# A change to a kernel

A Trainium2 kernel in Tile for eight cores. Each change is traced through the code before it is run; then its result is given, and at the end why.

## The inputs

From the reference program:

~~~python
kernel_name = 'mk_flamingo_gated_d1_seqx_r8_330a80'
~~~

The reference program's inputs, by name, type and shape, before any split over the cores:

~~~text
x: bfloat16 [8, 128, 128]
ctx_1024: bfloat16 [8, 128, 128]
g_xattn: bfloat16 [1]
g_ffn: bfloat16 [1]
L0_xattn_Wq: bfloat16 [128, 128]
L0_xattn_Wk: bfloat16 [128, 128]
L0_xattn_Wv: bfloat16 [128, 128]
L0_xattn_Wo: bfloat16 [128, 128]
L0_ffn_ln_gamma: bfloat16 [128]
L0_ffn_ln_beta: bfloat16 [128]
L0_ffn_router_w: bfloat16 [8, 128]
L0_ffn_gate_up_w: bfloat16 [8, 768, 128]
L0_ffn_down_w: bfloat16 [8, 128, 384]
L0_ffn_shared_gate_up_w: bfloat16 [256, 128]
L0_ffn_shared_down_w: bfloat16 [128, 128]
~~~

## The kernel

This version passes the check below.

~~~python
import concourse.bass as bass
import concourse.tile as tile
from concourse import mybir
from concourse.libnrt import (
    PhysicalAddress,
    get_dma_mask_from_physical,
    logical_to_physical_core_id,
)
F32 = mybir.dt.float32
F32R = mybir.dt.float32r
BF16 = mybir.dt.bfloat16
U32 = mybir.dt.uint32
ACT = mybir.ActivationFunctionType
ALU = mybir.AluOpType
AX = mybir.AxisListType
B = 8
S = 128
D = 128
E = 8
EPS = 1e-5
NEG = -1e9
SCALE = 8 ** -0.5
FOLD = float((1.0 + EPS) ** -0.5)
def input_shard_spec():
    return {
        "x": (("core_a", "core_b", "hbm"), None, None),
        "ctx_1024": (("core_a", "core_b", "hbm"), None, None),
    }
def kernel(tc: tile.TileContext, ins: dict, outs: list) -> None:
    nc = tc.nc
    out = outs[0]
    s, g, sp = nc.scalar, nc.gpsimd, nc.sync
    with tc.sbuf_pool(name="cst", bufs=1) as cst, tc.psum_pool(name="ps", bufs=1) as ps:
        def bank(tag, shape, dt, name):
            return ps.tile(shape, dt, name=name, tag=tag)
        def sb(shape, dt, name):
            return cst.tile(shape, dt, name=name)
        GROUPS = ((1, 2, 3, 4), (5, 6, 7))
        recv = [sb([32 * len(rs), 512], BF16, f"recv{i}") for i, rs in enumerate(GROUPS)]
        mine = sb([128, 128], BF16, "mine")
        with tc.manual_schedule():
            _compute(tc, ins, nc, bank, sb, mine)
        arrived = [tc.alloc_semaphore(f"arrived{i}") for i in range(2)]
        gathered = [tc.alloc_semaphore(f"gathered{i}") for i in range(2)]
        sent = tc.alloc_semaphore("sent")
        with tc.tile_critical(done={(gathered[0], 1): [recv[0]], (gathered[1], 1): [recv[1], mine]}):
            for arm in g.switch_core_id(n=128):
                rank = arm.logical % 8
                root = PhysicalAddress.from_phys(
                    logical_to_physical_core_id(arm.logical - rank, arm.node_id_4), arm.pa.node_id)
                total = [0, 0]
                for i, rs in enumerate(GROUPS):
                    for k, r in enumerate(rs):
                        src = PhysicalAddress.from_phys(
                            logical_to_physical_core_id(arm.logical - rank + r, arm.node_id_4), arm.pa.node_id)
                        m = get_dma_mask_from_physical(src.phys, root.phys)
                        total[i] += 4 * m.bit_count()
                        if r == rank:
                            for a in range(4):
                                g.remote_dma(
                                    recv[i][32 * k:32 * k + 32, 128 * a:128 * a + 128], mine[32 * a:32 * a + 32, :],
                                    remote_sem=arrived[i], local_sem=sent,
                                    pid=root.pnc, routing_id=root.rid, dma_engine_mask=m)
                            for t, sem in zip(recv, gathered):
                                g.memset(t[:].bitcast(F32), 0.0).then_inc(sem, 1)
                            g.wait_ge(sent, 4 * m.bit_count())
                if rank == 0:
                    for i in range(2):
                        g.wait_ge(arrived[i], total[i])
                        g.nop().then_inc(gathered[i], 1)
        s.dma_start(out=out[0].rearrange("(p a) d -> a p d", a=4), in_=mine[:])
        for i, rs in enumerate(GROUPS):
            sp.dma_start(out=out[rs[0]:rs[-1] + 1].rearrange("r (p a) d -> (r p) (a d)", a=4), in_=recv[i][:])
def _compute(tc, ins, nc, bank, sb, mine):
    v, s, g, pe, sp = nc.vector, nc.scalar, nc.gpsimd, nc.tensor, nc.sync
    x_sb = sb([128, 128], BF16, "x_sb")
    ctx_sb = sb([128, 128], BF16, "ctx_sb")
    wq = sb([128, 128], BF16, "wq")
    wk_ = sb([128, 128], BF16, "wk_")
    wv = sb([128, 128], BF16, "wv")
    wo = sb([128, 128], BF16, "wo")
    rw = sb([8, 128], BF16, "rw")
    vecs = sb([128, 4], BF16, "vecs")
    gb = sb([128, 128], BF16, "gb")
    brow = sb([1, 128], BF16, "brow")
    sp.dma_start(out=x_sb[:], in_=ins["x"][0])
    s.dma_start(out=ctx_sb[:], in_=ins["ctx_1024"][0])
    s.preload_act_table_set("natural_log_exp_and_others")
    s.dma_start(out=rw[:], in_=ins["L0_ffn_router_w"][:, :])
    sp.dma_start(out=wk_[:], in_=ins["L0_xattn_Wk"][:, :])
    sp.dma_start(out=wv[:], in_=ins["L0_xattn_Wv"][:, :])
    with nc.allow_non_contiguous_dma(reason="per-partition vectors"):
        sp.dma_start(out=vecs[:, 0:1], in_=ins["L0_ffn_ln_gamma"][:].unsqueeze(1))
    dif = sb([128, 128], F32, "dif")
    g.iota(dif[:], pattern=[[1, 128]], base=0, channel_multiplier=-1, allow_small_or_imprecise_dtypes=True)
    g.dma_start(out=wq[:], in_=ins["L0_xattn_Wq"][:, :])
    with nc.allow_non_contiguous_dma(reason="per-partition vectors"):
        g.dma_start(out=vecs[:, 2:3], in_=ins["g_xattn"][:].partition_broadcast(128))
        g.dma_start(out=vecs[:, 3:4], in_=ins["g_ffn"][:].partition_broadcast(128))
        g.dma_start(out=wo[:], in_=ins["L0_xattn_Wo"][:, :])
        g.dma_start(out=vecs[:, 1:2], in_=ins["L0_ffn_ln_beta"][:].unsqueeze(1))
        g.dma_start(out=gb[:], in_=ins["L0_ffn_ln_gamma"][:].partition_broadcast(128))
        g.dma_start(out=brow[:], in_=ins["L0_ffn_ln_beta"][:].unsqueeze(0))
    guT = sb([128, 1, 6144], BF16, "guT")
    sguT = sb([128, 1, 256], BF16, "sguT")
    dnT = sb([128, 3, 1024], BF16, "dnT")
    sdnT = sb([128, 1, 128], BF16, "sdnT")
    gu = ins["L0_ffn_gate_up_w"][:, :, :].rearrange("e f d -> (e f) d")
    dn = ins["L0_ffn_down_w"][:, :, :].rearrange("e d f -> (e d) f")
    for kind, i in (("h", 0), ("g", 0), ("d", 0), ("g", 1), ("g", 2), ("g", 3), ("s", 0), ("d", 1)):
        if kind == "g":
            sp.dma_start_transpose(out=guT[:, :, 1536 * i:1536 * i + 1536], in_=gu[1536 * i:1536 * i + 1536, :])
        elif kind == "d":
            sp.dma_start_transpose(out=dnT[:, :, 512 * i:512 * i + 512], in_=dn[512 * i:512 * i + 512, :])
        elif kind == "h":
            sp.dma_start_transpose(out=sguT[:], in_=ins["L0_ffn_shared_gate_up_w"][:, :])
        else:
            sp.dma_start_transpose(out=sdnT[:], in_=ins["L0_ffn_shared_down_w"][:, :])
    epst = sb([128, 1], F32, "epst")
    ident = sb([128, 128], BF16, "ident")
    neg_ident = sb([128, 128], BF16, "neg_ident")
    perm = sb([128, 128], BF16, "perm")
    mask_qk = sb([128, 128], BF16, "mask_qk")
    mask_kq = sb([128, 128], BF16, "mask_kq")
    sel = sb([128, 4], F32, "sel")
    vf = sb([128, 4, 4, 8], F32, "vf")
    vxp = sb([128, 2, 4, 160], BF16, "vxp")
    ones_e = sb([128, 4, 32], BF16, "ones_e")
    ones_r = sb([1, 128], BF16, "ones_r")
    oner = sb([1, 128], F32, "oner")
    epsr = sb([1, 1], F32, "epsr")
    identr = sb([128, 128], F32R, "identr")
    gbf = sb([128, 128], F32, "gbf")
    xw = sb([128, 144], F32R, "xw")
    v.memset(epst[:], EPS)
    v.memset(ones_r[:], 1.0)
    v.memset(oner[:], 1.0)
    v.memset(epsr[:], (128.0 * EPS * EPS / (1.0 + EPS)) ** 0.5)
    dif_p = dif[:].rearrange("k (p a) -> k a p", a=4)
    v.tensor_scalar(
        out=perm[:].rearrange("k (a p) -> k a p", a=4), in0=dif_p, scalar1=0.0, scalar2=None, op0=ALU.is_equal)
    v.tensor_scalar(out=mask_qk[:], in0=dif[:], scalar1=0.0, scalar2=NEG, op0=ALU.is_gt, op1=ALU.mult)
    v.tensor_scalar(out=ident[:], in0=dif[:], scalar1=0.0, scalar2=None, op0=ALU.is_equal)
    v.tensor_scalar(
        out=mask_kq[:].rearrange("k (a p) -> k a p", a=4), in0=dif_p, scalar1=0.0, scalar2=NEG,
        op0=ALU.is_lt, op1=ALU.mult)
    v.tensor_scalar(out=neg_ident[:], in0=ident[:], scalar1=-1.0, scalar2=None, op0=ALU.mult)
    v.tensor_scalar(out=xw[:, 0:128], in0=ident[:], scalar1=-1.0 / 128, scalar2=None, op0=ALU.add)
    v.tensor_reduce(
        out=sel[:].unsqueeze(2), in_=ident[:].rearrange("p (g j c) -> p j g c", g=4, j=4),
        axis=AX.XY, op=ALU.max)
    v.memset(ones_e[:], 0.0)
    for b in range(4):
        v.memset(ones_e[:, b, 8 * b:8 * b + 8], 1.0)
    v.memset(vxp[:, :, :, 0:128], 0.0)
    io = sb([128, 8], F32, "io")
    g.iota(io[:], pattern=[[1, 8]], base=0, channel_multiplier=0, allow_small_or_imprecise_dtypes=True)
    g.tensor_copy(out=identr[:], in_=ident[:])
    g.remote_dma_hostgen_rebase()
    sps = []
    for gi in range(4):
        t = bank(f"A{gi}", [128, 4, 128], F32, f"sps{gi}")
        pe.matmul(t[:], lhsT=perm[:], rhs=mask_qk[:].unsqueeze(1).to_broadcast([128, 4, 128]), start=True, stop=False)
        sps.append(t)
    stp = {}
    ST_BANK = {0: "B0", 1: "B2", 2: "B3", 3: "B1"}
    def st_bank(gi):
        stp[gi] = bank(ST_BANK[gi], [128, 4, 128], F32, f"stp{gi}")
    def st_mask(gi, j0=0, j1=4):
        pe.matmul(
            stp[gi][:, j0:j1, :], lhsT=ident[:],
            rhs=mask_kq[:].unsqueeze(1).to_broadcast([128, j1 - j0, 128]), start=j0 == 0, stop=False)
    def keep_warm(t, n):
        for _ in range(n):
            pe.matmul(t[:, 0, :], lhsT=ident[:], rhs=mask_qk[:], start=True, stop=True)
    pcw = bank("B0", [128, 2, 128], BF16, "pcw")
    pwq = bank("B1", [128, 128], BF16, "pwq")
    pxn = bank("B2", [128, 128], F32, "pxn")
    pk = bank("B3", [128, 4, 128], F32, "pk")
    st = sb([128, 6], F32, "st")
    mv = sb([128, 2], F32, "mv")
    rstd = sb([128, 1], F32, "rstd")
    xn = sb([128, 128], BF16, "xn")
    cT = sb([128, 2, 128], BF16, "cT")
    wqT = sb([128, 128], BF16, "wqT")
    wvT = sb([128, 128], BF16, "wvT")
    wo_p = sb([128, 128], F32R, "wo_p")
    ow = sb([128, 392], F32R, "ow")
    vecf = sb([128, 2], F32, "vecf")
    rwT = sb([128, 8], F32R, "rwT")
    rwTg = sb([128, 8], F32R, "rwTg")
    betb = sb([128, 128], F32R, "betb")
    xnT = sb([128, 128], BF16, "xnT")
    kx = sb([128, 4, 128], BF16, "kx")
    qT = sb([128, 128], BF16, "qT")
    tg = sb([128, 2], F32, "tg")
    v.bn_stats(out=st[:], in_=x_sb[:])
    v.bn_aggr(out=mv[:], in_=st[:])
    s.activation(out=rstd[:], in_=mv[:, 1:2], func=ACT.Ln, bias=epst[:])
    s.activation(out=rstd[:], in_=rstd[:], func=ACT.Exp, scale=-0.5)
    v.tensor_scalar(out=xn[:], in0=x_sb[:], scalar1=mv[:, 0:1], scalar2=rstd[:], op0=ALU.subtract, op1=ALU.mult)
    pe.transpose(pcw[:, 0, :], ctx_sb[:], ident[:])
    keep_warm(pk, 1)
    pe.transpose(pcw[:, 1, :], wk_[:], ident[:])
    s.copy(out=cT[:], in_=pcw[:])
    keep_warm(pk, 1)
    pe.transpose(pwq[:], wq[:], ident[:])
    s.copy(out=wqT[:], in_=pwq[:])
    keep_warm(pk, 2)
    prw = bank("B0", [128, 8], F32, "prw")
    pe.matmul(prw[:], lhsT=rw[:], rhs=ident[0:8, 0:8], start=True, stop=True)
    s.copy(out=rwT[:], in_=prw[:])
    pe.matmul(pxn[:], lhsT=xn[:], rhs=perm[:], start=True, stop=True)
    pe.matmul(pk[:, 0, :], lhsT=cT[:, 1, :], rhs=cT[:, 0, :], start=True, stop=True)
    s.copy(out=xnT[:], in_=pxn[:])
    v.tensor_tensor(
        out=kx[:],
        in0=pk[:, 0, :].unsqueeze(1).to_broadcast([128, 4, 128]),
        in1=sel[:].unsqueeze(2).to_broadcast([128, 4, 128]),
        op=ALU.mult,
    )
    pwv = bank("B1", [128, 128], BF16, "pwv")
    pe.transpose(pwv[:], wv[:], ident[:])
    s.copy(out=wvT[:], in_=pwv[:])
    st_bank(0)
    st_mask(0, 0, 3)
    pq = bank("B2", [128, 128], F32, "pq")
    pe.matmul(pq[:], lhsT=wqT[:], rhs=xnT[:], start=True, stop=True)
    st_mask(0, 3, 4)
    st_bank(3)
    st_mask(3, 0, 3)
    s.activation(out=tg[:], in_=vecs[:, 2:4], func=ACT.Exp, scale=2.0)
    s.copy(out=qT[:], in_=pq[:])
    v.tensor_scalar(out=tg[:], in0=tg[:], scalar1=1.0, scalar2=None, op0=ALU.add)
    v.reciprocal(out=tg[:], in_=tg[:])
    v.tensor_scalar(out=tg[:], in0=tg[:], scalar1=-2.0, scalar2=1.0, op0=ALU.mult, op1=ALU.add)
    v.tensor_scalar(
        out=wo_p[:].rearrange("p (j g c) -> p j g c", g=4, j=4),
        in0=wo[:].rearrange("p (g j c) -> p j g c", g=4, j=4), scalar1=tg[:, 0:1], scalar2=None, op0=ALU.mult)
    pv_ = bank("B3", [128, 128], F32, "pv_")
    pe.matmul(pv_[:], lhsT=cT[:, 0, :], rhs=wvT[:], start=True, stop=True)
    s.copy(out=vf[:], in_=pv_[:].rearrange("p (g j c) -> p j g c", g=4, j=4))
    vhi = vxp[:, 0].rearrange("p j (g c) -> p j g c", c=40)[:, :, :, 0:8]
    vlo = vxp[:, 1].rearrange("p j (g c) -> p j g c", c=40)[:, :, :, 0:8]
    g.tensor_copy(out=vecf[:], in_=vecs[:, 0:2])
    g.tensor_scalar(out=vecf[:, 0:1], in0=vecf[:, 0:1], scalar1=FOLD, scalar2=None, op0=ALU.mult)
    g.tensor_tensor(out=rwTg[:], in0=rwT[:], in1=vecf[:, 0:1].to_broadcast([128, 8]), op=ALU.mult)
    g.tensor_copy(out=betb[:], in_=vecf[:, 1:2].to_broadcast([128, 128]))
    g.tensor_copy(out=vhi, in_=vf[:])
    g.tensor_tensor(out=vlo, in0=vf[:], in1=vhi, op=ALU.subtract)
    mrow = sb([128, 16], BF16, "mrow")
    pT = sb([128, 16, 128], BF16, "pT")
    for gi in range(4):
        r = slice(32 * gi, 32 * gi + 32)
        pe.matmul(sps[gi][:], lhsT=qT[r, :], rhs=kx[r], start=False, stop=True, tile_position=(32 * gi, 0))
    st_mask(3, 3, 4)
    st_bank(1)
    st_mask(1)
    st_bank(2)
    st_mask(2)
    for j in range(4):
        for gi in range(4):
            r = slice(32 * gi, 32 * gi + 32)
            pe.matmul(
                stp[gi][:, j, :], lhsT=kx[r, j, :], rhs=qT[r, :], start=False, stop=False,
                tile_position=(32 * gi, 0))
    HALVES = {gi: [(0, 4)] for gi in range(4)}
    for gi in range(4):
        for j0, j1 in HALVES[gi]:
            v.tensor_reduce(
                out=mrow[:, 4 * gi + j0:4 * gi + j1], in_=sps[gi][:, j0:j1, :], axis=AX.X, op=ALU.max)
    def sub_max_pe(gi, j0=0, j1=4):
        for j in range(j0, j1):
            h = 4 * gi + j
            pe.matmul(
                stp[gi][:, j, :], lhsT=mrow[:, h:h + 1].to_broadcast([128, 128]), rhs=neg_ident[:],
                start=False, stop=j == 3)
    def sub_max_act(gi, j0=0, j1=4):
        s.activation(
            out=pT[:, 4 * gi + j0:4 * gi + j1, :], in_=stp[gi][:, j0:j1, :], func=ACT.Exp, scale=SCALE)
    def sub_max(gi):
        for half in HALVES[gi]:
            sub_max_pe(gi, *half)
            sub_max_act(gi, *half)
    den = bank("A1", [128, 128], F32, "den")
    num = bank("A2", [128, 128], F32, "num")
    acc = bank("A3", [128, 128], F32, "acc")
    def pv(gi):
        for part in range(3):
            for j in range(4):
                r = slice(32 * j, 32 * j + 32)
                p = pT[:, 4 * gi + j, :]
                if part == 0:
                    pe.matmul(
                        den[r, :], lhsT=ones_e[:, gi, :], rhs=p, start=gi == 0, stop=gi == 3,
                        tile_position=(0, 32 * j))
                else:
                    pe.matmul(
                        num[r, :], lhsT=vxp[:, part - 1, j, 32 * gi:32 * gi + 32], rhs=p,
                        start=gi == 0 and part == 1, stop=gi == 3 and part == 2, tile_position=(0, 32 * j))
    htg = sb([128, 2], F32, "htg")
    sub_max_pe(0)
    pwc = bank("A0", [128, 16], F32, "pwc")
    pe.matmul(pwc[:, 0:8], lhsT=xw[:, 0:128], rhs=rwTg[:], start=True, stop=True)
    pe.matmul(pwc[:, 8:16], lhsT=betb[:], rhs=rwT[:], start=True, stop=True)
    sub_max_act(0)
    s.copy(out=xw[:, 128:144], in_=pwc[:])
    g.tensor_scalar(out=htg[:], in0=tg[:, 1:2].to_broadcast([128, 2]), scalar1=0.5, scalar2=None, op0=ALU.mult)
    g.tensor_scalar(out=gbf[:], in0=gb[:], scalar1=FOLD, scalar2=None, op0=ALU.mult)
    sub_max(1)
    sub_max(2)
    pwo = bank("A0", [128, 392], F32, "pwo")
    pe.matmul(pwo[:, 0:136], lhsT=wo_p[:], rhs=xw[:, 0:136], start=True, stop=True)
    pe.matmul(pwo[:, 136:264], lhsT=x_sb[:], rhs=perm[:], start=True, stop=True)
    pe.matmul(pwo[:, 264:392], lhsT=wo_p[:], rhs=identr[:], start=True, stop=True)
    sub_max(3)
    pv(0)
    pv(1)
    pv(2)
    s.copy(out=ow[:, 0:264], in_=pwo[:, 0:264])
    warm = bank("B0", [128, 4, 128], F32, "warm")
    pv(3)
    x1v = bank("B2", [128, 129], F32, "x1v")
    x1 = bank("B1", [128, 136], F32, "x1")
    pe.matmul(acc[:], lhsT=perm[:], rhs=x_sb[:], start=True, stop=False)
    pe.matmul(x1v[:, 128:129], lhsT=oner[:], rhs=epsr[:], start=True, stop=False)
    pe.matmul(x1v[:, 0:128], lhsT=ow[:, 136:264], rhs=xw[:, 0:128], start=False, stop=False)
    pe.matmul(x1[:], lhsT=ow[:, 136:264], rhs=xw[:, 0:136], start=True, stop=False)
    keep_warm(warm, 5)
    oT = sb([128, 128], F32R, "oT")
    oTb = sb([128, 128], BF16, "oTb")
    owb = sb([128, 128], BF16, "owb")
    g.tensor_copy(out=owb[:], in_=ow[:, 0:128])
    lden = sb([128, 128], F32, "lden")
    rden = sb([128, 128], F32, "rden")
    s.activation(out=lden[:], in_=den[:], func=ACT.Ln)
    s.activation(out=rden[:], in_=lden[:], func=ACT.Exp, scale=-1.0)
    v.tensor_tensor(out=oTb[:], in0=num[:], in1=rden[:], op=ALU.mult)
    v.tensor_tensor(out=oT[:], in0=num[:], in1=rden[:], op=ALU.mult)
    s.copy(out=ow[:, 264:392], in_=pwo[:, 264:392])
    sq = sb([128, 129], F32, "sq")
    var = sb([128, 1], F32, "var")
    rs = sb([128, 1], F32, "rs")
    xg = sb([128, 128], BF16, "xg")
    drs = sb([128, 128], BF16, "drs")
    lg = sb([128, 8], F32, "lg")
    mx = sb([128, 8], F32, "mx")
    nT = sb([128, 128], BF16, "nT")
    sdnS = sb([128, 128], BF16, "sdnS")
    pn = bank("A2", [128, 128], F32, "pn")
    pe.matmul(x1v[:, 0:128], lhsT=oTb[:], rhs=owb[:], start=False, stop=True)
    s.activation(out=sq[:], in_=x1v[:], func=ACT.Square, accum_out=var[:])
    pe.matmul(x1[:], lhsT=oT[:], rhs=ow[:, 0:136], start=False, stop=True)
    v.tensor_tensor(out=xg[:], in0=x1[:, 0:128], in1=gbf[:], op=ALU.mult)
    pe.matmul(acc[:], lhsT=oT[:], rhs=ow[:, 264:392], start=False, stop=False)
    pe.matmul(pn[:], lhsT=brow[:], rhs=ones_r[:], start=True, stop=False)
    s.activation(out=rs[:], in_=var[:], func=ACT.Ln, scale=1.0 / 128)
    s.activation(out=rs[:], in_=rs[:], func=ACT.Exp, scale=-0.5)
    s.preload_act_table_set("silu_and_others")
    keep_warm(warm, 8)
    v.tensor_scalar(out=drs[:], in0=ident[:], scalar1=rs[:], scalar2=None, op0=ALU.mult)
    pe.matmul(pn[:], lhsT=xg[:], rhs=drs[:], start=False, stop=True)
    v.scalar_tensor_tensor(
        out=lg[:], in0=x1[:, 128:136], scalar=rs[:], in1=xw[:, 136:144], op0=ALU.mult, op1=ALU.add)
    v.max(out=mx[:], in_=lg[:])
    v.tensor_copy(out=nT[:], in_=pn[:])
    order = [(e, b) for e in range(6) for b in range(3)] + [(6, b) for b in range(3)] + [(8, 0)] + [(7, b) for b in range(3)]
    steps, at = [], 0
    for n in (2, 4, 4, 4, 4, 4, 3):
        steps.append(order[at:at + n])
        at += n
    last = {e: max(i for i, st_ in enumerate(steps) for x in st_ if x[0] == e) for e in range(9)}
    ypa = bank("A1", [128, 4, 128], F32, "ypa")
    gps, ups, hs, sgs, ybf = {}, {}, {}, {}, {}
    dc = sb([128, 6, 128], BF16, "dc")
    comb = sb([128, 8], F32, "comb")
    comw = sb([128, 1], BF16, "comw")
    cbb = sb([128, 128], BF16, "cbb")
    nTw = sb([128, 128], BF16, "nTw")
    def proj(i, half):
        if i >= len(steps):
            return
        n = len(steps[i])
        tag = ("B2", "B1", "A0")[i % 3] if half == 0 else ("B3", "B0", "A2", "B3", "B0", "B1", "B3")[i]
        t = bank(tag, [128, n, 128], F32, f"gu{half}_{i}")
        for k, (e, b) in enumerate(steps[i]):
            if e == 8:
                w = sguT[:, 0, 128 * half:128 * half + 128]
            else:
                c0 = e * 768 + half * 384 + b * 128
                w = guT[:, 0, c0:c0 + 128]
            rhs = nTw[:] if half and e == 7 else nT[:]
            pe.matmul(t[:, k, :], lhsT=w, rhs=rhs, start=True, stop=True)
        (ups if half else gps)[i] = t
    def silu(i):
        if i >= len(steps):
            return
        sgs[i] = sb([128, len(steps[i]), 128], F32, f"sg{i}")
        s.activation(out=sgs[i][:], in_=gps[i][:], func=ACT.Silu)
    def hmul(i):
        hs[i] = sb([128, len(steps[i]), 128], BF16, f"h{i}")
        v.tensor_tensor(out=hs[i][:], in0=ups[i][:], in1=sgs[i][:], op=ALU.mult)
    yps = {0: ypa}
    SLOT = {0: (0, 0), 1: (0, 1), 2: (1, 0), 3: (1, 1), 4: (0, 2), 5: (2, 0), 6: (1, 2)}
    def yslot(e):
        b, k = SLOT[e]
        return yps[b][:, k, :]
    def down(i, stop=False):
        n = len(steps[i])
        for k, (e, b) in enumerate(steps[i]):
            if e >= 7:
                w = sdnS[:] if e == 8 else dnT[:, b, e * 128:e * 128 + 128]
                pe.matmul(acc[:], lhsT=hs[i][:, k, :], rhs=w, start=False, stop=stop and k == n - 1)
            else:
                pe.matmul(
                    yslot(e), lhsT=hs[i][:, k, :], rhs=dnT[:, b, e * 128:e * 128 + 128], start=b == 0, stop=b == 2)
    def yevac(e, n=2):
        b, k = SLOT[e]
        t = sb([128, n, 128], BF16, f"y{e}")
        s.copy(out=t[:], in_=yps[b][:, k:k + n, :])
        for i in range(n):
            ybf[e + i] = t[:, i, :]
    def accum(e):
        pe.matmul(acc[:], lhsT=dc[:, e, :], rhs=ybf[e], start=False, stop=False)
    proj(0, 0)
    proj(1, 0)
    proj(0, 1)
    proj(1, 1)
    ix = sb([128, 8], U32, "ix")
    nb = sb([128, 1], F32, "nb")
    th = sb([128, 8], F32, "th")
    dn_ = sb([128, 8], F32, "dn_")
    ex = sb([128, 8], F32, "ex")
    zs = sb([128, 1], F32, "zs")
    cc = sb([128, 1], F32, "cc")
    u = sb([128, 1], F32, "u")
    ixf = sb([128, 2], F32, "ixf")
    ca = sb([128, 8], F32, "ca")
    cb = sb([128, 8], F32, "cb")
    ms = sb([128, 8], F32, "ms")
    md = sb([128, 8], F32, "md")
    v.tensor_scalar(out=nb[:], in0=mx[:, 0:1], scalar1=-0.5, scalar2=None, op0=ALU.mult)
    v.max_index(out=ix[:], in_max=mx[:], in_values=lg[:])
    s.activation(out=th[:], in_=mx[:], func=ACT.Tanh, scale=0.5, bias=nb[:])
    silu(0)
    v.tensor_scalar(out=dn_[:], in0=th[:], scalar1=-1.0, scalar2=1.0, op0=ALU.mult, op1=ALU.add)
    v.reciprocal(out=dn_[:], in_=dn_[:])
    proj(2, 0)
    silu(1)
    g.tensor_copy(out=ixf[:], in_=ix[:, 0:2])
    g.tensor_scalar(out=ca[:], in0=io[:], scalar1=ixf[:, 0:1], scalar2=htg[:, 0:1], op0=ALU.is_equal, op1=ALU.mult)
    g.tensor_scalar(out=cb[:], in0=io[:], scalar1=ixf[:, 1:2], scalar2=htg[:, 0:1], op0=ALU.is_equal, op1=ALU.mult)
    g.tensor_tensor(out=ms[:], in0=ca[:], in1=cb[:], op=ALU.add)
    g.tensor_tensor(out=md[:], in0=ca[:], in1=cb[:], op=ALU.subtract)
    hmul(0)
    v.scalar_tensor_tensor(out=ex[:], in0=th[:], scalar=1.0, in1=dn_[:], op0=ALU.add, op1=ALU.mult, accum_out=zs[:])
    g.tensor_scalar(out=cc[:], in0=ex[:, 1:2], scalar1=-0.5, scalar2=0.5, op0=ALU.mult, op1=ALU.add)
    g.tensor_tensor(out=sdnS[:], in0=sdnT[:, 0, :], in1=tg[:, 1:2].to_broadcast([128, 128]), op=ALU.mult)
    v.reciprocal(out=zs[:], in_=zs[:])
    proj(3, 0)
    proj(2, 1)
    silu(2)
    hmul(1)
    s.activation(out=u[:], in_=cc[:], func=ACT.Tanh, scale=zs[:])
    v.scalar_tensor_tensor(out=comb[:], in0=md[:], scalar=u[:], in1=ms[:], op0=ALU.mult, op1=ALU.add)
    proj(3, 1)
    down(0)
    proj(4, 0)
    silu(3)
    hmul(2)
    g.tensor_copy(out=comw[:], in_=comb[:, 7:8])
    def diag(e):
        g.tensor_tensor(
            out=dc[:, e:e + 2, :], in0=ident[:].unsqueeze(1).to_broadcast([128, 2, 128]),
            in1=comb[:, e:e + 2].unsqueeze(2).to_broadcast([128, 2, 128]), op=ALU.mult)
    diag(0)
    proj(5, 0)
    proj(4, 1)
    pcb = bank("B2", [128, 128], F32, "pcb")
    pe.matmul(pcb[:], lhsT=comw[:].to_broadcast([128, 128]), rhs=ident[:], start=True, stop=True)
    down(1)
    silu(4)
    s.copy(out=cbb[:], in_=pcb[:])
    g.tensor_tensor(out=nTw[:], in0=nT[:], in1=cbb[:], op=ALU.mult)
    diag(2)
    diag(4)
    hmul(3)
    silu(5)
    yevac(0)
    yps[1] = bank("A2", [128, 4, 128], F32, "ypb")
    down(2)
    proj(5, 1)
    proj(6, 0)
    proj(6, 1)
    hmul(4)
    down(3)
    silu(6)
    hmul(5)
    yevac(2)
    yps[2] = bank("A0", [128, 1, 128], F32, "yp5")
    down(4)
    accum(0)
    accum(1)
    hmul(6)
    yevac(4, 1)
    yevac(5, 1)
    down(5)
    accum(2)
    accum(3)
    y6 = sb([128, 128], F32, "y6")
    v.tensor_scalar(out=y6[:], in0=yslot(6), scalar1=comb[:, 6:7], scalar2=None, op0=ALU.mult)
    accum(4)
    accum(5)
    down(6, stop=True)
    v.tensor_tensor(out=mine[:], in0=y6[:], in1=acc[:], op=ALU.add)
~~~

## The check

Each version is built for the chip and then run in the instruction-level simulator with its race detector on. The run must end, and the outputs must be finite and agree with the reference within bounds. A version can fail by a data race, a semaphore race, a deadlock, NaN or inf, wrong values, a read of memory that it has not written, or a refusal by the build. The simulator fills memory that was never written with NaN and refuses most reads of bytes that still belong to an earlier tile. Tile gives a tile its slot at its first write; tiles of one tag take their slots in the order in which the code first writes them, while other ready work may be reordered; a deadlock over slots is found when the kernel is built.

## Change 1, to the kernel above

~~~diff
--- before.py
+++ after.py
@@ -86,7 +86,6 @@
     sp.dma_start(out=x_sb[:], in_=ins["x"][0])
     s.dma_start(out=ctx_sb[:], in_=ins["ctx_1024"][0])
     s.preload_act_table_set("natural_log_exp_and_others")
-    s.dma_start(out=rw[:], in_=ins["L0_ffn_router_w"][:, :])
     sp.dma_start(out=wk_[:], in_=ins["L0_xattn_Wk"][:, :])
     sp.dma_start(out=wv[:], in_=ins["L0_xattn_Wv"][:, :])
     with nc.allow_non_contiguous_dma(reason="per-partition vectors"):
@@ -94,6 +93,7 @@
     dif = sb([128, 128], F32, "dif")
     g.iota(dif[:], pattern=[[1, 128]], base=0, channel_multiplier=-1, allow_small_or_imprecise_dtypes=True)
     g.dma_start(out=wq[:], in_=ins["L0_xattn_Wq"][:, :])
+    g.dma_start(out=rw[:], in_=ins["L0_ffn_router_w"][:, :])
     with nc.allow_non_contiguous_dma(reason="per-partition vectors"):
         g.dma_start(out=vecs[:, 2:3], in_=ins["g_xattn"][:].partition_broadcast(128))
         g.dma_start(out=vecs[:, 3:4], in_=ins["g_ffn"][:].partition_broadcast(128))
@@ -152,7 +152,6 @@
     v.memset(ones_e[:], 0.0)
     for b in range(4):
         v.memset(ones_e[:, b, 8 * b:8 * b + 8], 1.0)
-    v.memset(vxp[:, :, :, 0:128], 0.0)
     io = sb([128, 8], F32, "io")
     g.iota(io[:], pattern=[[1, 8]], base=0, channel_multiplier=0, allow_small_or_imprecise_dtypes=True)
     g.tensor_copy(out=identr[:], in_=ident[:])
@@ -173,9 +172,9 @@
     def keep_warm(t, n):
         for _ in range(n):
             pe.matmul(t[:, 0, :], lhsT=ident[:], rhs=mask_qk[:], start=True, stop=True)
-    pcw = bank("B0", [128, 2, 128], BF16, "pcw")
+    pc = bank("B0", [128, 128], BF16, "pc")
+    pw = bank("B2", [128, 128], BF16, "pw")
     pwq = bank("B1", [128, 128], BF16, "pwq")
-    pxn = bank("B2", [128, 128], F32, "pxn")
     pk = bank("B3", [128, 4, 128], F32, "pk")
     st = sb([128, 6], F32, "st")
     mv = sb([128, 2], F32, "mv")
@@ -198,21 +197,22 @@
     v.bn_aggr(out=mv[:], in_=st[:])
     s.activation(out=rstd[:], in_=mv[:, 1:2], func=ACT.Ln, bias=epst[:])
     s.activation(out=rstd[:], in_=rstd[:], func=ACT.Exp, scale=-0.5)
+    v.tensor_copy(out=cT[:, 0, :], in_=pc[:])
     v.tensor_scalar(out=xn[:], in0=x_sb[:], scalar1=mv[:, 0:1], scalar2=rstd[:], op0=ALU.subtract, op1=ALU.mult)
-    pe.transpose(pcw[:, 0, :], ctx_sb[:], ident[:])
+    pe.transpose(pc[:], ctx_sb[:], ident[:])
     keep_warm(pk, 1)
-    pe.transpose(pcw[:, 1, :], wk_[:], ident[:])
-    s.copy(out=cT[:], in_=pcw[:])
-    keep_warm(pk, 1)
+    pe.transpose(pw[:], wk_[:], ident[:])
+    s.copy(out=cT[:, 1, :], in_=pw[:])
     pe.transpose(pwq[:], wq[:], ident[:])
     s.copy(out=wqT[:], in_=pwq[:])
-    keep_warm(pk, 2)
-    prw = bank("B0", [128, 8], F32, "prw")
+    keep_warm(pk, 3)
+    pe.matmul(pk[:, 0, :], lhsT=cT[:, 1, :], rhs=cT[:, 0, :], start=True, stop=True)
+    pxn = bank("B0", [128, 128], F32, "pxn")
+    pe.matmul(pxn[:], lhsT=xn[:], rhs=perm[:], start=True, stop=True)
+    s.copy(out=xnT[:], in_=pxn[:])
+    prw = bank("B2", [128, 8], F32, "prw")
     pe.matmul(prw[:], lhsT=rw[:], rhs=ident[0:8, 0:8], start=True, stop=True)
     s.copy(out=rwT[:], in_=prw[:])
-    pe.matmul(pxn[:], lhsT=xn[:], rhs=perm[:], start=True, stop=True)
-    pe.matmul(pk[:, 0, :], lhsT=cT[:, 1, :], rhs=cT[:, 0, :], start=True, stop=True)
-    s.copy(out=xnT[:], in_=pxn[:])
     v.tensor_tensor(
         out=kx[:],
         in0=pk[:, 0, :].unsqueeze(1).to_broadcast([128, 4, 128]),
@@ -240,6 +240,9 @@
     pv_ = bank("B3", [128, 128], F32, "pv_")
     pe.matmul(pv_[:], lhsT=cT[:, 0, :], rhs=wvT[:], start=True, stop=True)
     s.copy(out=vf[:], in_=pv_[:].rearrange("p (g j c) -> p j g c", g=4, j=4))
+    s.activation(
+        out=vxp[:].rearrange("p a j c -> p (a j) c")[:, :, 0:128],
+        in_=ident[:].unsqueeze(1).to_broadcast([128, 8, 128]), func=ACT.Copy, scale=0.0)
     vhi = vxp[:, 0].rearrange("p j (g c) -> p j g c", c=40)[:, :, :, 0:8]
     vlo = vxp[:, 1].rearrange("p j (g c) -> p j g c", c=40)[:, :, :, 0:8]
     g.tensor_copy(out=vecf[:], in_=vecs[:, 0:2])
~~~

### Trace

1. Hunks in order.
 - a. The load of `rw` leaves the `s` queue and becomes a `g.dma_start` after the load of `wq`.
 - b. `v.memset(vxp[:, :, :, 0:128], 0.0)` is removed.
 - c. The two-half tile `pcw` (B0) becomes `pc` (B0) and `pw` (B2), and the early `pxn` on B2 goes.
 - d. A new `v.tensor_copy(out=cT[:, 0, :], in_=pc[:])` enters between the `rstd` activations and the `xn` instruction. The transposes write `pc` and `pw`, and `s.copy` fills only `cT[:, 1, :]`.
 - e. The `pk` product moves up, `pxn` moves to B0, `prw` moves to B2, and the warm-up matmuls change from 1+1+2 to 1+3.
 - f. `s.activation(... func=ACT.Copy, scale=0.0)` zeroes `vxp` before `vhi` and `vlo` are written.

2. Hunk a. The tile is `rw`, [8, 128] BF16. Both source and destination keep the form that the old load had, and only the issuing queue differs. The Trainium skill says that DMAs issued from SP, ACT and POOL run on the same 16 engines, so the route to memory is unchanged. The only reader is `pe.matmul(prw[:], lhsT=rw[:], rhs=ident[0:8, 0:8], ...)`. It is traced after the load, so Tile gives it a dependency on the load's completion. This closes.

3. Hunks b and f. Are all bytes of `vxp` that the matmuls read still written? `pv` reads `vxp[:, part - 1, j, 32 * gi:32 * gi + 32]`, which covers columns 0 to 31 for gi=0, 32 to 63 for gi=1, and 96 to 127 for gi=3. The new write covers `[:, 0:128]` of `p (a j) c`. Per partition the strides are 640 for `a` and 160 for `j`, and 4*160 = 640, so `a j` merges into 8 rows with step 160. The input is `ident` broadcast to [128, 8, 128], so the counts agree at 8*128 elements. The function is Copy with scale 0.0 on values 0 and 1, which gives 0. `ident` is written by a vector instruction far above.

4. Do the zeros land before the values? `vhi` covers columns 40g to 40g+7, that is 0-7, 40-47, 80-87 and 120-127, all inside 0:128. `g.tensor_copy(out=vhi, in_=vf[:])` and the `vlo` subtraction are traced after the activation and overlap its output, so they take a write-after-write dependency on it. An SBUF output in BF16 from ScalarE is legal. No other reader of `vxp` comes earlier. `vxp` is therefore sound.

5. Hunk c, banks. With `bufs=1`, the order of first writes on B0 is `pc`, `pxn`, `stp0`; on B2 it is `pw`, `prw`, `pq`, `stp1`; on B1 it is `pwq`, `pwv`, `stp3`; on B3 it is `pk`, `pv_`, `stp2`. `stp1` on B2 follows the read of `pq` by `s.copy(out=qT[:], ...)`. `prw` on B2 needs the read of `pw` by `s.copy(out=cT[:, 1, :], in_=pw[:])`, which is traced before it. `stp0` on B0 needs the read of `pxn` by `s.copy(out=xnT[:], in_=pxn[:])`, also traced before. No ring of waits appears among these.

6. Hunk d, the new vector copy. Who writes `pc` before it is read? The printed order is:
 - `s.activation(out=rstd[:], in_=rstd[:], func=ACT.Exp, scale=-0.5)`
 - `v.tensor_copy(out=cT[:, 0, :], in_=pc[:])`
 - `v.tensor_scalar(out=xn[:], ...)`
 - `pe.transpose(pc[:], ctx_sb[:], ident[:])`

 The sole writer of `pc` comes two instructions after the read. `pc` is created only by `bank("B0", [128, 128], BF16, "pc")`, and no earlier line writes it. B0 has no earlier tile either: `sps` sits on A0 to A3, and `st_bank` is called only later.

7. Could the dependency tracker order the copy after the transpose? Tile builds its read-after-write edges from the access history as the instructions are traced. At the copy the history of `pc` is empty, so no edge from the transpose exists. When the transpose is traced, it finds an earlier read of `pc` and can only take a write-after-read edge, which holds the transpose behind the copy. `_compute` runs inside `tc.manual_schedule()`, whose definition is not printed, but no line of the diff adds a manual edge from the transpose to the copy.

8. Consequence. A tile gets its slot at its first write, and at the copy `pc` has had none. The copy is thus a read of a tile with no written bytes. If it reaches the simulator, the bank's bytes were never written in this kernel, and they hold the NaN fill. `cT[:, 0, :]` would take that content, and both `pe.matmul(pk[:, 0, :], lhsT=cT[:, 1, :], rhs=cT[:, 0, :], ...)` and `pe.matmul(pv_[:], lhsT=cT[:, 0, :], ...)` would consume it. The event met first is the read itself.

9. Does some other line fill `cT[:, 0, :]` afterwards? The old `s.copy(out=cT[:], in_=pcw[:])` is gone, and its replacement writes index 1 only. So the context transpose never reaches `cT`, on any schedule that honours the traced order.

10. Hunk e. `pk[:, 0, :]` with start=True follows the warm-up matmuls on the same tile and overwrites them. `pxn` reads `xn` and `perm`, both written above. `rwT` is read by `g.tensor_tensor(out=rwTg[:], ...)`, traced later. The vector copy out of PSUM is a legal operand: one PSUM input and an SBUF output. These places add no fault.

11. Weighing. The one fault is the vector copy of `pc`, traced ahead of its only writer. It does not depend on timing, because the traced order itself puts the read first. A build refusal for a tile that has no slot at the read is the nearest alternative, and NaN would be only the follow-on of the same read. The forecast is a failure by a read of memory that was never written.

Verdict before the run: it reads memory that it has not written, or goes out of bounds (chance of passing: 4 in 100).

### Result

The version read memory that it had not written, or went out of bounds.

~~~text
concourse.bass_interp.WorkerFailure: Worker process crashed during simulation: 1 (exit code 1), 2 (exit code 1), 3 (exit code 1), 4 (exit code 1), 5 (exit code 1), 6 (exit code 1), 7 (exit code 1), 8 (exit code 1)
Worker 1 raised RuntimeError: Attempt to read data for psum tensor pc_187 (id: 5) accessed memory that's uninitialized
(The other workers' errors are in this exception's `raised`, and on stderr.)
~~~

## Trying a fix

Step 6 already found this fault. The message names `pc_187`, a psum tensor that is uninitialized when read: it is the tile `pc` on bank B0, read by the new `v.tensor_copy(out=cT[:, 0, :], in_=pc[:])` ahead of its transpose. The transpose has to be traced first.

~~~diff
--- before.py
+++ after.py
@@ -198,7 +198,7 @@
     s.activation(out=rstd[:], in_=mv[:, 1:2], func=ACT.Ln, bias=epst[:])
     s.activation(out=rstd[:], in_=rstd[:], func=ACT.Exp, scale=-0.5)
+    pe.transpose(pc[:], ctx_sb[:], ident[:])
     v.tensor_copy(out=cT[:, 0, :], in_=pc[:])
     v.tensor_scalar(out=xn[:], in0=x_sb[:], scalar1=mv[:, 0:1], scalar2=rstd[:], op0=ALU.subtract, op1=ALU.mult)
-    pe.transpose(pc[:], ctx_sb[:], ident[:])
     keep_warm(pk, 1)
     pe.transpose(pw[:], wk_[:], ident[:])
~~~

The transpose now fills `pc` before the copy is traced, so the copy waits for it. The order within each engine stays as the change wrote it, and the transpose needs only `ctx_sb` and `ident`, so no ring of waits forms. `pxn` takes B0 after the copy. What remains is what the crash hid, chiefly the zeros that `ACT.Copy` with `scale=0.0` must write into `vxp`; columns 0 to 127 suffice there. Chance of passing: 91 in 100.

The patched version passed the check.

The pass confirms that the traced order of `pc` was the fault and that nothing hidden behind it fails the check; the patched version was not run on a chip. The patch cures the fault: the one order it adds is the needed wait of the copy for the transpose, and nothing of the change is given up. The `vxp` zeros and the bank moves passed only together, so no hunk is proven alone.

## Why change 1 failed

Tile makes a read wait only for writes already in the access history, so a writer traced later is held behind the read. The rule comes from the language's dependency tracking. Before the change, both transposes into `pcw` were traced above `s.copy(out=cT[:], in_=pcw[:])`, which protected the read.

A chip would compute wrong values: the Trainium skill's PSUM page says that a kernel starts with whatever the previous kernel on that core left in PSUM, or with 0.0 if it is the first in a fresh process, so the copy would take stale data or zeros into the key and value products.

The trace in hindsight. Steps 6 and 7 decided it, and they hold. Step 8 left a build refusal open, which step 11 repeated as the nearest alternative; the result settles it, since the build passed and the simulator refused the read. Step 7 left `tc.manual_schedule()` open, whose definition is not printed; the result shows that it supplied no edge from the transpose to the copy. The patched version keeps the `vxp` activation, the bank reuse and the `rw` move that steps 2 to 5 and 10 closed, and it passes. The trace named no second fault. The first run stopped at this read and could not show one, and the run of the patched version showed none.

To carry over. When a change adds or moves a read or a write of a tile, check that the writes whose data each read needs are traced above that read, because Tile orders a read only after writes already traced.
